# A change to a kernel

A Trainium2 kernel in raw Bass. Each change is traced through the code before it is run; then its result is given, and at the end why.

## The inputs

The reference program's inputs, by name, type and shape:

~~~text
x: float32 [4, 256, 256]
fside_BxSxS_0: float32 [4, 256, 256]
cond_512: float32 [4, 64]
L0_cond_w: float32 [256]
L0_cond_u: float32 [256]
L0_ffn_router: float32 [256, 8]
L0_ffn_w_up_gate: float32 [8, 256, 352]
L0_ffn_w_down: float32 [8, 176, 256]
L0_ffn_shared_w_up_gate: float32 [256, 1408]
L0_ffn_shared_w_down: float32 [704, 256]
L1_cond_w: float32 [256]
L1_cond_u: float32 [256]
L1_ffn_W_up: float32 [256, 256]
L1_ffn_W_down: float32 [256, 256]
L1_ffn_W_gate: float32 [8, 256]
L1_ffn_W_expert: float32 [256, 256]
~~~

## The kernel

This version passes the check below. Parts that the changes do not touch are left out, as marked.

~~~python
from contextlib import ExitStack
import concourse.bass as bass
from concourse import mybir
F32 = mybir.dt.float32
F32R = mybir.dt.float32r
BF16 = mybir.dt.bfloat16
U32 = mybir.dt.uint32
ALU = mybir.AluOpType
ACT = mybir.ActivationFunctionType
AX = mybir.AxisListType
P = 128
B, T, C = 4, 256, 256
CH = C // P
NT = B * T // P
TB = T // P
E, CAP = 8, 320
I, J = 176, 704
IA = 112
IB = I - IA
JC = J // P
JR = J - JC * P
SLOTS = E * CAP
SLOT_TILES = (CAP + P - 1) // P
EXP30 = 10686474581524.463
ROUNDS = ((0, 2), (2, 3), (3, 4))
NCHUNK = JC + 1
L1W = CH * (3 * C + E)
L1X = CH * (2 * C + E)
SPLIT = 1
EARLY_AT = 1
EARLY = 7
FILL = {3: 15, 9: 2}
AHEAD = 5
HIGH_AT = (2, 4)
HOLD = (1, 4)
SILU_FIRST = (2, 3, 4, 5, 7, 8, 9, 12, 13, 14, 18)
TURN_AT = (5, 11, 15)
ROUTE_AT = (5, 12, 15)
RANK_AT = (7, 13, 16)
PLACE_AT = (6, 13, 15)
LOW_AT = (5, 7)
WARM = (4, 2, 3)
FETCH_AT = 34
STEPS = 6
STEPS0 = (4, 1, 1, 2, 0, 0, 0, 2, 1, 4, 0, 1, 2, 0, 0, 0, 0, 0, 0)
STEPS1 = (0, 0, 0, 0, 0, 0, 0, 0, 0, 0, 0, 0, 1, 0, 1, 1, 0, 0, 1, 1, 0, 0, 1, 3, 1, 0, 0, 2, 3, 0, 1, 1, 0, 3, 0, 3, 0, 0, 1, 0, 0, 0, 0)
DOWN_BEHIND = (9, 12, 17)
TAKE_BEHIND = (15, 17, 18)
GATE_AT = (7, 8)
SPREAD = {6: 0, 8: 1, 9: 1, 10: 1, 13: 8, 15: 8}
H0_ON_VECTOR = (0, 3)
Q1_ON_VECTOR = (0, 3)
PADS_AT = (5, 5, 5, 5, 5, 5)
def adaln_ffn(nc, x_cm, x_tm, k_cm, cond, wu, router, sup, sdn, mup, mdn, l1w, out):
    slots_in = nc.dram_tensor("slots_in", (SLOTS, C), F32).ap()
    slots_out = nc.dram_tensor("slots_out", (SLOTS, C), F32).ap()
    with ExitStack() as ctx:
        def sb(name, shape, dt=F32):
            return ctx.enter_context(nc.sbuf_tensor(name, shape, dt))
        def sem(name):
            return ctx.enter_context(nc.semaphore(name))
        def sems(name, n):
            return [sem(f"{name}{i}") for i in range(n)]
        k = sb("k", [P, B, CH, T])
        xc = sb("xc", [P, B, CH, T])
        xt = sb("xt", [P, NT, C])
        ek = sb("ek", [P, B, CH, T])
        ekv = sb("ekv", [P, B, CH, T])
        euk = sb("euk", [P, 2, B, CH, T])
        nf = sb("nf", [P, CH, T])
# ... lines 71 to 88 left out
        turn = sb("turn", [P, CH, P + E])
        sup_s = sb("sup_s", [P, CH * 2 * J])
        sdn_s = sb("sdn_s", [P, NCHUNK, C])
        mup_s = sb("mup_s", [P, E, CH, 2 * I])
        mdn_s = sb("mdn_s", [IA, E, 2, C])
        ident = sb("ident", [P, P])
        before = sb("before", [P, P], BF16)
        ones = sb("ones", [P, P], BF16)
        iota_e = sb("iota_e", [P, E])
        gate_a = sb("gate_a", [P, 2, CAP])
        hid = sb("hid", [P, 2, NCHUNK, T])
        buf = sb("buf", [P, 2, 5, C])
        mup_w = sb("mup_w", [P, 2, 2, CH, 2 * I], F32R)
        bufT = sb("bufT", [P, 2, 2, CH, 2 * CAP], F32R)
        hidm = sb("hidm", [IA, 2, 2, SLOT_TILES * P])
        outb = sb("outb", [P, 2, 3, C])
        zero = outb[:].rearrange("p k r d -> p (k r d)")[:, 0:512]
        got = buf[:].rearrange("p q r d -> p (q r) d")[:, 0:8].rearrange("p (k n) d -> p k n d", k=2)
        got2 = mup_s[:].rearrange("p e c m -> p (e c m)")[:, 0:2 * TB * 2 * C].rearrange("p (k n d) -> p k n d", k=2, n=TB * 2)
        h1, hid1 = (hid[:, i, 0:2 * CH].rearrange("p (k c) t -> p k c t", k=2) for i in range(2))
        l1_r = bufT[:, 0].rearrange("p k c s -> p (k c s)")[:, 0:2 * L1X].rearrange("p (k w) -> p k w", k=2)
        h1_r = bufT[:, 1].rearrange("p k c s -> p (k c s)")[:, 0:4 * CH * T].rearrange("p (q k c t) -> p q k c t", q=2, k=2, c=CH)
        l1_s = htok[:].rearrange("p n d -> p (n d)")[:, 0:L1W]
        lg = sb("lg", [P, NT, E])
        top8 = sb("top8", [P, NT, 8])
        idx8 = sb("idx8", [P, NT, 8], U32)
        oh = sb("oh", [P, 2, NT, E])
        hot = sb("hot", [P, NT, E], BF16)
        ohp = sb("ohp", [P, 2, NT, E])
        pos = sb("pos", [P, 2, NT])
        posc = sb("posc", [P, 2, NT])
        over = sb("over", [P, 2, NT])
        slot = sb("slot", [P, 2, NT])
        valid = sb("valid", [P, 2, NT])
        put_at = sb("put_at", [P, 2, NT], U32)
# ... lines 124 to 128 left out
        dtop1 = sb("dtop1", [P, B, TB])
        dth1 = sb("dth1", [P, B, TB])
        rw = sb("rw", [P, B, 3, TB])
        def bank(name):
            return ctx.enter_context(nc.psum_tensor(name, [P, 512], F32))
        hb = [bank(f"hb{i}") for i in range(3)] + [bank("dk")]
        dn = [bank(f"dn{i}") for i in range(2)]
        tp = [bank(f"tp{i}") for i in range(2)]
        ub = hb[0:3] + dn
        pair = hb[3][:, T:2 * T]
        cap_c, floor_c = (hb[3][:, 2 * B * CH + i:2 * B * CH + i + 1] for i in range(2))
        decay = hb[3][:, 0:2 * B * CH].rearrange("p (l b c) -> p l b c", l=2, b=B)
        shared = [("shared", b, j) for b in range(B) for j in range(NCHUNK)]
        chunks = shared[:(B - 1) * NCHUNK + SPLIT]
        nearly = len(chunks)
        chunks += [("expert", e, j) for e in range(E) for j in range(2)]
        nlate = len(chunks)
        chunks += shared[nearly:]
        nchunks = len(chunks)
        chunk_banks, unit = [], 0
        for u, (kind, _, j) in enumerate(chunks):
            n = 2 if kind == "expert" and j == 0 else 1
            if u < AHEAD:
                chunk_banks.append([u])
                continue
            chunk_banks.append([(unit + i) % 3 for i in range(n)])
            unit += n
        steps0 = [(0, b, i) for b in range(1, B) for i in range(STEPS)]
        steps1 = [(1, b, i) for b in range(B) for i in range(STEPS)]
        plan = []
        for c in range(nchunks + B):
            n0 = STEPS0[c] if c < len(STEPS0) else 0
            n1 = STEPS1[c] if c < len(STEPS1) else 0
            if c == nchunks + B - 1:
                n0, n1 = len(steps0), len(steps1)
            plan.append([steps0.pop(0) for _ in range(n0)] + [steps1.pop(0) for _ in range(n1)])
        def tiles_done(n):
            return CH + n
        def chunk_before(c):
            need = 0
            for b_ in chunk_banks[c]:
                last = max((i for i in range(c) if b_ in chunk_banks[i]), default=-1)
                need = max(need, last + 1)
            return need
        ld_k, ld_x = sems("ld_k", B), sems("ld_x", B)
        ld_small, ld_cond, ld_router = sem("ld_small"), sem("ld_cond"), sem("ld_router")
        ld_sup, ld_sdn, ld_xt = sems("ld_sup", 3), sem("ld_sdn"), sem("ld_xt")
        ld_mup, ld_mdn = sems("ld_mup", E // 2), sem("ld_mdn")
        ld_l1 = sem("ld_l1")
        consts = sem("consts")
        zeroed = sem("zeroed")
        padded = sem("padded")
        capped = sem("capped")
        exp_done = sem("exp_done")
        ek_ready = sems("ek_ready", B)
        euk_ready = sems("euk_ready", B)
# ... lines 185 to 204 left out
        lg_ready = sem("lg_ready")
        den_summed = sem("den_summed")
        paired = sem("paired")
        rden_ready = sem("rden_ready")
        gated = sem("gated")
        hot_ready = sem("hot_ready")
        pos_ready = sem("pos_ready")
        dtop_ready = sem("dtop_ready")
        dth_ready = sem("dth_ready")
        put_ready = sem("put_ready")
        routed = sem("routed")
        up_ready = sem("up_ready")
        silu_ready = sem("silu_ready")
        hid_ready = sem("hid_ready")
        sh_ready = sem("sh_ready")
        sh_taken = sem("sh_taken")
        scattered = sem("scattered")
        ld_head = sems("ld_head", E // 2)
        ld_buf = sems("ld_buf", E // 2)
        btp_ready = sem("btp_ready")
        bufT_high = sem("bufT_high")
        bufT_ready = sem("bufT_ready")
        mup_high = sem("mup_high")
        mup_low = sem("mup_low")
        mo_ready = sem("mo_ready")
# ... lines 230 to 241 left out
        up1_ready = sem("up1_ready")
        hid1_ready = sem("hid1_ready")
        ex_ready = sem("ex_ready")
        dtop1_ready = sem("dtop1_ready")
        dth1_ready = sem("dth1_ready")
        rw_ready = sem("rw_ready")
        ex_taken = sem("ex_taken")
        ex_added = sem("ex_added")
        y_ready = sem("y_ready")
        y_done = sem("y_done")
        stored = sem("stored")
        block = ctx.enter_context(nc.Block())
        def got_of(b, j, i):
            g = got if b < 2 else got2
            return g[:, j, (b % 2) * TB + i]
        def store_expert(sp, e):
            rows = slots_out[e * CAP:(e + 1) * CAP]
            sp.wait_ge(mo_taken, 2 * e + 1)
            sp.dma_start(rows[0:2 * P].rearrange("(r p) d -> p r d", p=P), outb[:, e % 2, 0:2]).then_inc(written[e % 2], 16)
            sp.wait_ge(mo_taken, 2 * (e + 1))
            sp.dma_start(rows[2 * P:CAP], outb[0:CAP - 2 * P, e % 2, 2]).then_inc(written[e % 2], 16)
        @block.sync
        def _(sp):
            sp.dma_start(cond_s[:], cond.unsqueeze(0).to_broadcast([P, B, 64])).then_inc(ld_cond, 16)
            sp.dma_start(k[:, 0], k_cm[:, 0]).then_inc(ld_k[0], 16)
            sp.dma_start(xc[:, 0], x_cm[:, 0]).then_inc(ld_x[0], 16)
            sp.dma_start(turn[:, 0, P:], router[:, 0]).then_inc(ld_router, 16)
            sp.dma_start(turn[:, 1, 0:E], router[:, 1]).then_inc(ld_router, 16)
            for b in range(1, B):
                sp.dma_start(k[:, b], k_cm[:, b]).then_inc(ld_k[b], 16)
            sp.dma_start(xc[:, 1], x_cm[:, 1]).then_inc(ld_x[1], 16)
            for i, (a, z) in enumerate(((0, 1024), (1024, 2048), (2048, 2 * CH * J))):
                sp.dma_start(sup_s[:, a:z], sup[:, a:z]).then_inc(ld_sup[i], 16)
            sp.dma_start(xc[:, 2], x_cm[:, 2]).then_inc(ld_x[2], 16)
            sp.dma_start(sdn_s[:, 0:JC], sdn[0:JC * P].rearrange("(j p) d -> p j d", p=P)).then_inc(ld_sdn, 16)
            sp.dma_start(sdn_s[0:JR, JC], sdn[JC * P:J]).then_inc(ld_sdn, 16)
            sp.dma_start(xc[:, 3], x_cm[:, 3]).then_inc(ld_x[3], 16)
            def load_mup(q):
                sp.dma_start(mup_s[:, 2 * q:2 * q + 2], mup[:, 2 * q:2 * q + 2]).then_inc(ld_mup[q], 16)
# ... lines 281 to 283 left out
            for i in range(10):
                sp.dma_start(slots_in[i * 256:(i + 1) * 256].rearrange("(p r) d -> p (r d)", r=2),
                             zero).then_inc(zeroed, 16)
            sp.dma_start(mdn_s[:, :, 0], mdn[:, 0:IA].rearrange("e i d -> i e d")).then_inc(ld_mdn, 16)
            sp.dma_start(mdn_s[0:IB, :, 1], mdn[:, IA:I].rearrange("e i d -> i e d")).then_inc(ld_mdn, 16)
            for q in range(1, E // 2):
                load_mup(q)
            def load_pair(q):
                if q >= 2:
                    sp.wait_ge(btp_ready, 3 * (q - 1))
                rows = slots_in[q * 2 * CAP:(q + 1) * 2 * CAP].rearrange("(r p) d -> p r d", p=P)
                sp.dma_start(buf[:, q % 2, 0:2], rows[:, 0:2]).then_inc(ld_head[q], 16)
                sp.dma_start(buf[:, q % 2, 2:], rows[:, 2:]).then_inc(ld_buf[q], 16)
# ... lines 297 to 310 left out
        def _(pool):
# ... lines 312 to 325 left out
            def values(b):
                pool.wait_ge(ek_ready[b], 1)
                nc.gpsimd.tensor_tensor(ekv[:, b], ek[:, b], k[:, b], ALU.mult).then_inc(ekv_ready, 1)
            def bonus(l, b):
                n = l * B + b
                if l == 0:
                    pool.wait_ge(euk_ready[b], 1)
                else:
                    pool.wait_ge(capped, b + 1)
                if 2 <= n < B + 2:
                    pool.wait_ge(h0_ready[n - 2], CH if n == 2 else 1)
                elif n >= B + 2:
                    pool.wait_ge(q1_ready, n - 1 - B)
                nc.gpsimd.tensor_tensor(euv[:, n % 2], euk[:, l, b], k[:, b], ALU.mult).then_inc(euv_ready, 1)
            def first_half(c):
                pool.wait_ge(euv_ready, 1)
                pool.wait_ge(bwd_done, 2 * c + 1)
                nc.gpsimd.tensor_tensor(euk[:, 0, 0, c], euk[:, 0, 0, c], df[:, c], ALU.add).then_inc(den_summed, 1)
                pool.wait_ge(bwd_done, 2 * c + 2)
                nc.gpsimd.tensor_tensor(euv[:, 0, c], euv[:, 0, c], nf[:, c], ALU.add).then_inc(num_ready[0], 1)
                pool.wait_ge(num_ready[0], c + 1)
                pool.wait_ge(gate_ready, 1)
                nc.gpsimd.tensor_tensor(euv[:, 0, c], euv[:, 0, c], xc[:, 0, c], ALU.mult).then_inc(gated, 1)
            def denominator(l, b):
                n = l * B + b
                pool.wait_ge(euv_ready, n + 1)
                pool.wait_ge(bwd_done, 4 * n + CH)
                nc.gpsimd.tensor_tensor(euk[:, l, b], euk[:, l, b], df[:], ALU.add).then_inc(den_summed, 1)
            def numerator(l, b):
                n = l * B + b
                pool.wait_ge(bwd_done, 4 * (n + 1))
                if n in HOLD:
                    pool.wait_ge(paired, n)
                nc.gpsimd.tensor_tensor(euv[:, n % 2], euv[:, n % 2], nf[:], ALU.add).then_inc(num_ready[n], 1)
            def gate_num(b):
                pool.wait_ge(num_ready[b], 1)
                pool.wait_ge(gate_ready, b + 1)
                nc.gpsimd.tensor_tensor(euv[:, b % 2], euv[:, b % 2], xc[:, b], ALU.mult).then_inc(gated, 1)
            def hidden0(b):
                pool.wait_ge(gated, tiles_done(b))
                pool.wait_ge(rden_ready, tiles_done(b))
                nc.gpsimd.tensor_tensor(xc[:, b], euv[:, b % 2], rden[:], ALU.mult).then_inc(h0_ready[b], 1)
            def base1(b):
                pool.wait_ge(num_ready[B + b], 1)
                pool.wait_ge(rden_ready, tiles_done(B + b))
                nc.gpsimd.tensor_tensor(euk[:, 1, b], euv[:, b % 2], rden[:], ALU.mult).then_inc(q1_ready, 1)
            def scatter(n):
                for j in range(2):
                    nc.gpsimd.indirect_dma_start(
                        out=slots_in, out_offset=bass.IndirectOffsetOnAxis(ap=put_at[:, j, n:n + 1], axis=0),
                        in_=htok[:, n], in_offset=None, bounds_check=SLOTS - 1, oob_is_err=False).then_inc(scattered, 16)
            spread = [0]
            def scatter_behind(step):
                while spread[0] < SPREAD.get(step, 0):
                    for r, (b0, b1) in enumerate(ROUNDS):
                        if spread[0] == b0 * TB:
                            if r == 0:
                                pool.wait_ge(zeroed, 160)
                            pool.wait_ge(put_ready, r + 1)
                            pool.wait_ge(htok_ready, b1 * TB)
                    scatter(spread[0])
                    spread[0] += 1
            pads = (hid[JR:P, :, JC], sdn_s[JR:P, JC], hidm[IB:IA, :, 1], mdn_s[IB:IA, :, 1], hidm[0:IB, :, 1, CAP:], hidm[:, :, 0, CAP:])
            def pads_behind(step):
                for i, pad in enumerate(pads):
                    if PADS_AT[i] == step:
                        nc.gpsimd.memset(pad, 0.0).then_inc(padded, 1)
                        pool.wait_ge(padded, i + 1)
            def low_mup(e):
                pool.wait_ge(mup_high, e + 1)
                nc.gpsimd.tensor_tensor(mup_w[:, e % 2, 1], mup_s[:, e], mup_w[:, e % 2, 0].bitcast(F32), ALU.subtract).then_inc(mup_low, 1)
            def lows_behind(step):
                for e, at in enumerate(LOW_AT):
                    if at == step:
                        low_mup(e)
# ... lines 401 to 427 left out
            def behind_steps(c):
                for l, b, step in plan[c]:
                    if l == 1 and step == 0:
                        bonus(1, b)
                    elif l == 1 and step == 2:
                        denominator(1, b)
                    elif l == 1 and step == 3:
                        numerator(1, b)
                    elif l == 1 and step == 5 and b not in Q1_ON_VECTOR:
                        base1(b)
# ... lines 438 to 449 left out
            def gather(b):
                if b == 2:
                    pool.wait_ge(up_ready, nlate)
                for i in range(TB):
                    for j in range(2):
                        nc.gpsimd.indirect_dma_start(
                            out=got_of(b, j, i), out_offset=None, in_=slots_out,
                            in_offset=bass.IndirectOffsetOnAxis(ap=get_at[:, j, b * TB + i:b * TB + i + 1], axis=0)).then_inc(gathered[b][i], 16)
            def add_expert(b):
                for i in range(TB):
                    n = b * TB + i
                    pool.wait_ge(ex_taken, n + 1)
                    nc.gpsimd.tensor_tensor(xt[:, n], gate_a[:, i, 0:C], xt[:, n], ALU.add).then_inc(ex_added, 1)
            gather(0)
            for c in range(nlate + 1, nchunks):
# ... lines 465 to 475 left out
        def _(act):
# ... lines 477 to 483 left out
            def exp_k(b):
                act.wait_ge(ld_k[b], 16)
                nc.scalar.activation(ek[:, b], k[:, b], ACT.Exp).then_inc(exp_k_done, 1)
            def exp_uk0(b):
                for c in range(CH):
                    nc.scalar.activation(euk[:, 0, b, c], k[:, b, c], ACT.Exp, bias=wu_s[:, 2, c:c + 1]).then_inc(exp_u_done, 1)
            def exp_uk1(b):
                for c in range(CH):
                    nc.scalar.activation(euk[:, 1, b, c], k[:, b, c], ACT.Exp, bias=wu_s[:, 3, c:c + 1]).then_inc(exp1_done, 1)
            def gate_x(b):
                act.wait_ge(ld_x[b], 16)
                nc.scalar.activation(xc[:, b], xc[:, b], ACT.Tanh, scale=0.5).then_inc(tanh_done, 1)
                act.wait_ge(tanh_done, b + 1)
                if b == 0:
                    act.wait_ge(oscale_ready, 1)
                nc.scalar.activation(xc[:, b], xc[:, b], ACT.Identity, bias=oscale[:, b:b + 1], scale=oscale[:, b:b + 1]).then_inc(gate_ready, 1)
            def scale_fwd(l, b, part):
                fwd, dst = ((df, gd), (nf, gn))[part]
                for c in range(CH):
                    n = 4 * (l * B + b) + CH * part + c + 1
                    act.wait_ge(fwd_done, n)
                    if n > 4:
                        act.wait_ge(bwd_done, 4 if n <= 8 else n - 4)
                    nc.scalar.activation(dst[:, c, 0:T - 1], fwd[:, c, 0:T - 1], ACT.Copy,
                                         scale=gain[:, l, b, c:c + 1]).then_inc(scaled, 1)
            def scales(c):
                for l, b, step in plan[c]:
                    if step < 2 and c > 0:
                        scale_fwd(l, b, step)
            exp_k(0)
# ... lines 514 to 522 left out
                    exp_k(b + 1)
            for b in range(B):
                exp_uk1(b)
            nc.scalar.activation(spare[:], zsum[:], ACT.Silu).then_inc(silu_loaded, 1)
            def turned(b):
                act.wait_ge(htp_ready, b + 1)
                for i in range(TB):
                    rows = tp[i][:, 0:2 * (P + E)].rearrange("p (c d) -> p c d", d=P + E)[:, :, 0:P]
                    nc.scalar.copy(htok[:, b * TB + i].rearrange("p (c d) -> p c d", d=P), rows).then_inc(htok_ready, 1)
                for i in range(TB):
                    nc.scalar.copy(lg[:, b * TB + i], tp[i][:, P:P + E]).then_inc(lg_ready, 1)
            def silu(c):
                act.wait_ge(up_ready, c + 1)
                if c >= 2:
                    act.wait_ge(hid_ready, c - 1)
                bank0 = ub[chunk_banks[c][0]]
                kind, _, j = chunks[c]
                if kind == "shared":
                    if j < JC:
                        src, dst = bank0[:, 0:T], gate_a[:, c % 2, 0:T]
                    else:
                        src, dst = bank0[P - JR:P, 0:T], gate_a[0:JR, c % 2, 0:T]
                elif j == 0:
                    src, dst = bank0[0:IA, 0:CAP], gate_a[0:IA, c % 2]
                else:
                    src, dst = bank0[P - IB:P, 0:CAP], gate_a[0:IB, c % 2]
                nc.scalar.activation(dst, src, ACT.Silu).then_inc(silu_ready, 1)
            def take_bufT(t):
                q, i = divmod(t, 3)
                act.wait_ge(btp_ready, t + 1)
                n = min(2, 5 - 2 * i)
                dst = bufT[:, q % 2, 0, :, 2 * i * P:(2 * i + n) * P]
                src = tp[t % 2][:, 0:n * CH * P].rearrange("p (c s) -> p c s", c=CH)
                nc.scalar.copy(dst, src).then_inc(bufT_high, 1)
            def high_mup(e):
                act.wait_ge(ld_mup[e // 2], 16)
                if e >= 2:
                    act.wait_ge(up_ready, nearly + 2 * (e - 1))
                nc.scalar.copy(mup_w[:, e % 2, 0], mup_s[:, e]).then_inc(mup_high, 1)
            def take_out(e):
                if e >= 2:
                    act.wait_ge(written[e % 2], 32 * (e // 2))
                act.wait_ge(mo_ready, 2 * e + 1)
                nc.scalar.copy(outb[:, e % 2, 0:2], dn[0][:].rearrange("p (r d) -> p r d", r=2)).then_inc(mo_taken, 1)
                act.wait_ge(mo_ready, 2 * e + 2)
                nc.scalar.copy(outb[0:CAP - 2 * P, e % 2, 2], dn[1][0:CAP - 2 * P, 0:C]).then_inc(mo_taken, 1)
            if STEPS0[0] >= 1:
                scale_fwd(0, 1, 0)
            turned(0)
# ... lines 572 to 592 left out
            for e in range(E + 1):
# ... lines 594 to 609 left out
                if e == E - 2:
                    act.wait_ge(ld_l1, 16)
                    act.wait_ge(up_ready, nearly + 2 * (E - 2))
                    nc.scalar.copy(l1_r[:, 0], l1_s[:, 0:L1X]).then_inc(l1_high, 1)
            for c in range(nlate, nchunks):
                scales(c)
                silu(c)
            def tanh_x1(b):
                act.wait_ge(x1T_ready, b + 1)
                if b >= 2:
                    act.wait_ge(ex_ready, b - 1)
                nc.scalar.activation(h1[:, b % 2], tp[b % 2][:].rearrange("p (c t) -> p c t", c=CH), ACT.Tanh, scale=0.5).then_inc(tanh1_done, 1)
            def high_h1(b):
                act.wait_ge(h1_gated, CH * (b + 1))
                act.wait_ge(up_ready, nlate)
                if b >= 3:
                    act.wait_ge(ex_ready, b - 1)
                nc.scalar.copy(h1_r[:, b % 2, 0], h1[:, b % 2]).then_inc(h1_high, 1)
            tanh_x1(0)
            act.wait_ge(halfo_ready, 1)
            for b in range(B):
# ... lines 631 to 641 left out
                if 1 <= b < B - 1:
# ... lines 643 to 650 left out
                    for i in range(TB):
                        if b >= 2:
                            act.wait_ge(ex_added, (b - 2) * TB + i + 1)
                        nc.scalar.activation(gate_a[:, i, 0:C], hb[2 + i][:, 0:C], ACT.Copy, scale=rw[:, b, 2, i:i + 1]).then_inc(ex_taken, 1)
        @block.vector
        def _(v):
            ticks = [0]
            def tick(ins):
                ticks[0] += 1
                ins.then_inc(vec, 1)
                return ticks[0]
            def after(n):
                v.wait_ge(vec, n)
# ... lines 664 to 675 left out
            def halves():
                v.wait_ge(oscale_ready, 1)
                tick(nc.vector.tensor_scalar(minus[:], oscale[:], -0.5, None, ALU.mult))
                nc.vector.tensor_scalar(halfo[:], oscale[:], 0.5, None, ALU.mult).then_inc(halfo_ready, 1)
                v.wait_ge(halfo_ready, 1)
            def forward(src, fwd, l, b):
                for c in range(CH):
                    d = decay[:, l, b, c:c + 1].to_broadcast([P, T])
                    nc.vector.tensor_tensor_scan(fwd[:, c], d, src[:, b, c], 0.0, ALU.mult, ALU.add).then_inc(fwd_done, 1)
            def backward(both, gained, l, b, first):
                for c in range(CH):
                    v.wait_ge(scaled, first + c)
                    d = decay[:, l, b, c:c + 1].to_broadcast([P, T - 1])
                    nc.vector.tensor_tensor_scan(rev(both[:, c, 0:T - 1]), d, rev(gained[:, c, 0:T - 1]), both[:, c, T - 1:T],
                                                 ALU.mult, ALU.add).then_inc(bwd_done, 1)
            v.wait_ge(bounds, 2)
            def cap_euk1(b):
                v.wait_ge(exp1_done, CH * (b + 1))
                nc.vector.tensor_tensor(euk[:, 1, b], euk[:, 1, b], cap_c.unsqueeze(2).to_broadcast([P, CH, T]), ALU.min).then_inc(capped, 1)
            def cap_ek(b):
                v.wait_ge(exp_k_done, b + 1)
                nc.vector.tensor_tensor(ek[:, b], ek[:, b], cap_c.unsqueeze(2).to_broadcast([P, CH, T]), ALU.min).then_inc(ek_ready[b], 1)
            def cap_euk0(b):
                v.wait_ge(exp_u_done, CH * (b + 1))
                nc.vector.tensor_tensor(euk[:, 0, b], euk[:, 0, b], cap_c.unsqueeze(2).to_broadcast([P, CH, T]), ALU.min).then_inc(euk_ready[b], 1)
            def wkv(l, b, step):
# ... lines 702 to 707 left out
                elif step == 1:
                    v.wait_ge(ekv_ready, b + 1)
                    v.wait_ge(num_ready[n - 1], CH if n == 1 else 1)
                    forward(ekv, nf, l, b)
                    if l == 0 and b + 1 < B:
# ... lines 713 to 721 left out
                elif step == 4:
                    v.wait_ge(den_summed, tiles_done(n))
                    after(tick(nc.vector.tensor_tensor(pair, eu[:, 1], floor_c.to_broadcast([P, T]), ALU.max)))
                    nc.vector.scalar_tensor_tensor(out=pair, in0=eu[:, 0], scalar=1e-8, in1=pair, op0=ALU.max, op1=ALU.mult).then_inc(paired, 1)
                    v.wait_ge(paired, n)
                    after(tick(nc.vector.reciprocal(pair, pair)))
                else:
# ... lines 729 to 732 left out
                    nc.vector.scalar_tensor_tensor(out=rden[:], in0=eu[:, ::-1], scalar=1e-8, in1=pair.unsqueeze(1).to_broadcast([P, CH, T]),
                                                   op0=ALU.max, op1=ALU.mult).then_inc(rden_ready, 1)
                    if l == 0 and b in H0_ON_VECTOR:
                        v.wait_ge(rden_ready, tiles_done(n))
                        v.wait_ge(gated, tiles_done(b))
                        nc.vector.tensor_tensor(xc[:, b], euv[:, b % 2], rden[:], ALU.mult).then_inc(h0_ready[b], 1)
                        v.wait_ge(h0_ready[b], 1)
                    if l == 1 and b in Q1_ON_VECTOR:
# ... lines 741 to 744 left out
            def first_tile():
# ... lines 746 to 751 left out
                for c in range(CH):
# ... lines 753 to 760 left out
                    v.wait_ge(den_summed, c + 1)
                    after(tick(nc.vector.tensor_tensor(pair, eu, floor_c.to_broadcast([P, T]), ALU.max)))
                    nc.vector.reciprocal(rden[:, c], pair).then_inc(rden_ready, 1)
                    if c == 1:
                        cap_euk0(1)
                    v.wait_ge(rden_ready, c + 1)
                    v.wait_ge(gated, c + 1)
                    nc.vector.tensor_tensor(xc[:, 0, c], euv[:, 0, c], rden[:, c], ALU.mult).then_inc(h0_ready[0], 1)
                v.wait_ge(h0_ready[0], CH)
            def hidden(c):
                v.wait_ge(silu_ready, c + 1)
                banks = [ub[i] for i in chunk_banks[c]]
                kind, b, j = chunks[c]
                if kind == "shared":
                    if b >= 2:
                        v.wait_ge(sh_ready, b - 1)
                    if j < JC:
                        up, g, dst = banks[0][:, T:2 * T], gate_a[:, c % 2, 0:T], hid[:, b % 2, j]
                    else:
                        up, g, dst = banks[0][0:JR, 0:T], gate_a[0:JR, c % 2, 0:T], hid[0:JR, b % 2, j]
                else:
                    e = b
                    if e >= 2:
                        v.wait_ge(mo_ready, 2 * (e - 1))
                    if j == 0:
                        up, g, dst = banks[1][0:IA, 0:CAP], gate_a[0:IA, c % 2], hidm[:, e % 2, 0, 0:CAP]
                    else:
                        up, g, dst = banks[0][0:IB, 0:CAP], gate_a[0:IB, c % 2], hidm[0:IB, e % 2, 1, 0:CAP]
                nc.vector.tensor_tensor(dst, up, g, ALU.mult).then_inc(hid_ready, 1)
            def low_bufT(t):
                q, i = divmod(t, 3)
                v.wait_ge(bufT_high, t + 1)
                n = min(2, 5 - 2 * i)
                at = slice(2 * i * P, (2 * i + n) * P)
                src = tp[t % 2][:, 0:n * CH * P].rearrange("p (c s) -> p c s", c=CH)
                nc.vector.tensor_tensor(bufT[:, q % 2, 1, :, at], src, bufT[:, q % 2, 0, :, at].bitcast(F32),
                                        ALU.subtract).then_inc(bufT_ready, 1)
            def take_shared(b):
                v.wait_ge(sh_ready, b + 1)
                if b == 0:
                    v.wait_ge(ld_xt, 16)
                t = xt[:, b * TB:(b + 1) * TB]
                nc.vector.tensor_tensor(t, dn[b % 2][:].rearrange("p (n d) -> p n d", n=TB), t, ALU.add).then_inc(sh_taken, 1)
# ... lines 804 to 833 left out
            def fetch():
                tick(nc.vector.tensor_scalar(posc[:], pos[:], float(CAP - 1), None, ALU.min))
                after(tick(nc.vector.tensor_scalar(valid[:], pos[:], float(CAP), None, ALU.is_lt)))
                tick(nc.vector.scalar_tensor_tensor(out=get_at[:], in0=idx8[:, :, 0:2].rearrange("p n j -> p j n"), scalar=float(CAP), in1=posc[:],
                                                    op0=ALU.mult, op1=ALU.add))
                v.wait_ge(dth_ready, len(ROUNDS))
                tick(nc.vector.tensor_scalar(cw[:, 0], dth[:], 0.5, 0.5, ALU.mult, ALU.add))
                after(tick(nc.vector.tensor_scalar(cw[:, 1], dth[:], -0.5, 0.5, ALU.mult, ALU.add)))
                nc.vector.tensor_tensor(cw[:], cw[:], valid[:], ALU.mult).then_inc(routed, 1)
# ... lines 843 to 886 left out
            def gate_x1(b):
                v.wait_ge(tanh1_done, b + 1)
                v.wait_ge(q1_ready, b + 1)
                for c in range(CH):
                    nc.vector.scalar_tensor_tensor(out=h1[:, b % 2, c], in0=h1[:, b % 2, c], scalar=1.0, in1=euk[:, 1, b, c],
                                                   op0=ALU.add, op1=ALU.mult).then_inc(h1_gated, 1)
# ... lines 893 to 897 left out
            for b in range(B):
# ... lines 899 to 918 left out
                if direct:
                    v.wait_ge(rw_ready, 1 if b == 0 else 4 * (B - 2) + 2)
                    for i in range(TB):
                        n_ = b * TB + i
# ... lines 923 to 927 left out
                for i in range(TB):
                    n_ = b * TB + i
                    if direct:
                        v.wait_ge(ex_taken, n_ + 1)
                    else:
                        v.wait_ge(ex_added, n_ - TB + 1)
                    v.wait_ge(y_ready, n_ + 1)
                    nc.vector.tensor_tensor(xt[:, n_], dn[i][:, 0:C], xt[:, n_], ALU.add).then_inc(y_done, 1)
        @block.tensor
        def _(pe):
            def mm(dst, w, m, first, last):
                return nc.tensor.matmul(dst, w, m, start=first, stop=last)
            def first_products():
                for c in range(CH):
                    pe.wait_ge(h0_ready[0], c + 1)
                    for i in range(TB):
                        at = c * P
                        last = nc.tensor.matmul(tp[i][:, at:at + P + E], xc[:, 0, c, i * P:(i + 1) * P], turn[:, c],
                                                start=c == 0, stop=c == CH - 1, skip_group_check=True)
                    if c == CH - 1:
                        last.then_inc(htp_ready, 1)
                    for u in range(AHEAD):
                        if c == 0:
                            pe.wait_ge(ld_sup[u // 2], 16)
                        for half in range(2):
                            at = u * CH * 2 * P + c * 2 * P + half * P
                            last = nc.tensor.matmul(ub[u][:, half * T:half * T + T], sup_s[:, at:at + P], xc[:, 0, c],
                                                    start=c == 0 and half == 0, stop=c == CH - 1, skip_group_check=True)
                        if c == CH - 1:
                            last.then_inc(up_ready, 1)
            def idle_products(n, bank_):
                for _ in range(n):
                    mm(bank_[:, 0:T], ident[:], k[:, 0, 0], True, True)
            def turn_rows(b):
                pe.wait_ge(h0_ready[b], 1)
                if b >= 1:
                    pe.wait_ge(lg_ready, b * TB)
                for r in range(1, len(ROUNDS)):
                    if b == ROUNDS[r][0]:
                        pe.wait_ge(put_ready, r)
                for i in range(TB):
                    for c in range(CH):
                        at = c * P
                        last = nc.tensor.matmul(tp[i][:, at:at + P + E], xc[:, b, c, i * P:(i + 1) * P], turn[:, c],
                                                start=c == 0, stop=c == CH - 1, skip_group_check=True)
                last.then_inc(htp_ready, 1)
            def shared_up(u):
                _, b, j = chunks[u]
                if b == 0 and j % 2 == 0:
                    pe.wait_ge(ld_sup[j // 2], 16)
                if chunk_before(u):
                    pe.wait_ge(hid_ready, chunk_before(u))
                bank_ = ub[chunk_banks[u][0]]
                for half in range(2 if j < JC else 1):
                    for c in range(CH):
                        wcols = 2 * P if j < JC else 2 * JR
                        at = j * CH * 2 * P + c * wcols + half * P
                        last = mm(bank_[:, half * T:half * T + T], sup_s[:, at:at + P], xc[:, b, c], c == 0, c == CH - 1)
                last.then_inc(up_ready, 1)
            def shared_down(b, tiles=range(TB)):
                if b == 0:
                    pe.wait_ge(ld_sdn, 32)
                    pe.wait_ge(padded, 6)
                last_chunk = chunks.index(("shared", b, JC))
                pe.wait_ge(hid_ready, last_chunk)
                if b >= 2:
                    pe.wait_ge(sh_taken, b - 1)
                if b == B - 1:
                    pe.wait_ge(mo_taken, 2 * E)
                for i in tiles:
                    for j in range(NCHUNK):
                        if j == JC and i == 0:
                            pe.wait_ge(hid_ready, last_chunk + 1)
                        last = mm(dn[b % 2][:, i * C:(i + 1) * C], hid[:, b % 2, j, i * P:(i + 1) * P], sdn_s[:, j],
                                  j == 0, j == NCHUNK - 1)
                if i == TB - 1:
                    last.then_inc(sh_ready, 1)
            def ranks(r):
                b0, b1 = ROUNDS[r]
                n0, n1 = b0 * TB, b1 * TB
                pe.wait_ge(hot_ready, r + 1)
                pe.wait_ge(lg_ready, b1 * TB)
                mm(tp[0][:, n0 * E:n1 * E], before[:], hot[:, n0:n1], True, n1 == 1)
                for n in range(n1 - 1):
                    lo = max(n + 1, n0)
                    last = mm(tp[0][:, lo * E:n1 * E], ones[:], hot[:, n:n + 1].to_broadcast([P, n1 - lo, E]), False, n == n1 - 2)
                last.then_inc(pos_ready, 1)
            pe.wait_ge(consts, 7 + E)
# ... lines 1016 to 1019 left out
            for u in range(nearly):
                if u in FILL:
                    pe.wait_ge(lg_ready, TB * (1 + sum(at < u for at in TURN_AT)))
                    idle_products(FILL[u], tp[1])
                if u in TURN_AT:
# ... lines 1025 to 1027 left out
                for r in range(len(ROUNDS)):
                    if u == RANK_AT[r]:
                        ranks(r)
                if u in DOWN_BEHIND:
                    shared_down(DOWN_BEHIND.index(u))
            def slots_T(t):
                q, i = divmod(t, 3)
                if i < 2:
                    pe.wait_ge((ld_head, ld_buf)[i][q], 16)
                if t >= 2:
                    pe.wait_ge(bufT_ready, t - 1)
                else:
                    pe.wait_ge(put_ready, len(ROUNDS))
                n = min(2, 5 - 2 * i)
                for c in range(CH):
                    for k_ in range(n):
                        at = (c * n + k_) * P
                        last = nc.tensor.transpose(tp[t % 2][:, at:at + P], buf[:, q % 2, 2 * i + k_, c * P:(c + 1) * P], ident[:])
                last.then_inc(btp_ready, 1)
            def expert_up(e):
                pe.wait_ge(mup_low, e + 1)
                pe.wait_ge(bufT_ready, 3 * (e // 2) + 2 + e % 2)
                for j in range(2):
                    u = nearly + 2 * e + j
                    pe.wait_ge(hid_ready, chunk_before(u))
                    for half in range(2 - j):
                        at, m = (half * IA, IA) if j == 0 else (2 * IA, 2 * IB)
                        dst = ub[chunk_banks[u][half]][0:m, 0:CAP]
                        for c in range(CH):
                            w = mup_w[:, e % 2, 0, c, at:at + m], mup_w[:, e % 2, 1, c, at:at + m]
                            x_ = [bufT[:, (e // 2) % 2, part, c, (e % 2) * CAP:(e % 2 + 1) * CAP] for part in range(2)]
                            mm(dst, w[0], x_[0], c == 0, False)
                            mm(dst, w[0], x_[1], False, False)
                            last = mm(dst, w[1], x_[0], False, c == CH - 1)
                    last.then_inc(up_ready, 1)
            def expert_down(e):
                if e == 0:
                    pe.wait_ge(sh_taken, B - 1)
                    pe.wait_ge(ld_mdn, 32)
                pe.wait_ge(hid_ready, nearly + 2 * e + 2)
                for r in range(SLOT_TILES):
                    if e >= 1 and r != 1:
                        pe.wait_ge(mo_taken, 2 * (e - 1) + (1 if r == 0 else 2))
                    for j in range(2):
                        last = mm(dn[r // 2][:, (r % 2) * C:(r % 2 + 1) * C], hidm[:, e % 2, j, r * P:(r + 1) * P],
                                  mdn_s[:, e, j], j == 0, j == 1)
                    if r >= 1:
                        last.then_inc(mo_ready, 1)
            pe.wait_ge(sh_taken, 2)
            idle_products(WARM[0], dn[1])
            for t in range(3):
                slots_T(t)
# ... lines 1080 to 1095 left out
            def turn_x1(b):
                if b >= 2:
                    pe.wait_ge(tanh1_done, b - 1)
                for i in range(TB):
                    pe.wait_ge(x1_ready, b * TB + i + 1)
                    for c in range(CH):
                        last = nc.tensor.transpose(tp[b % 2][:, c * T + i * P:c * T + (i + 1) * P], xt[:, b * TB + i, c * P:(c + 1) * P], ident[:])
                last.then_inc(x1T_ready, 1)
# ... lines 1104 to 1152 left out
def rev(a):
    return a[:, ::-1]
# ... lines 1155 to 1158 left out
    def channels(a):
        return a.transpose(2, 0, 1).reshape(CH, P, B, T).transpose(1, 2, 0, 3)
    def rows(w):
        return w.reshape(CH, P, -1).transpose(1, 0, 2)
# ... lines 1163 to 1182 left out
def kernel(**inputs):
    import numpy as np
    import concourse.bacc as bacc
    from concourse.bass_utils import run_bass_kernel_spmd
    arrays = {n: np.ascontiguousarray(a) for n, a in _lay_out(**{n: np.asarray(a) for n, a in inputs.items()}).items()}
    nc = bacc.Bacc("TRN2", target_bir_lowering=False, num_devices=1)
    args = {n: nc.dram_tensor(n, a.shape, F32, kind="ExternalInput").ap() for n, a in arrays.items()}
    out = nc.dram_tensor("out", (B * T, C), F32, kind="ExternalOutput").ap()
    adaln_ffn(nc, **args, out=out)
    r = run_bass_kernel_spmd(nc, [arrays], core_ids=[0])
    return r.results[0]["out"].reshape(B, T, C)
~~~

## The check

Each version is built for the chip and then run in the instruction-level simulator with its race detector on. The run must end, and the outputs must be finite and agree with the reference within bounds. A version can fail by a data race, a semaphore race, a deadlock, NaN or inf, wrong values, a read of memory that it has not written, or a refusal by the build. The simulator fills memory that was never written with NaN and refuses most reads of bytes that still belong to an earlier tile.

## Change 1, to the kernel above

~~~diff
--- before.py
+++ after.py
@@ -24,32 +24,34 @@
 EXP30 = 10686474581524.463
 ROUNDS = ((0, 2), (2, 3), (3, 4))
 NCHUNK = JC + 1
+UNITS = ((0, 1), (2, 3), (4,), (5,))
+NU = len(UNITS)
 L1W = CH * (3 * C + E)
 L1X = CH * (2 * C + E)
 SPLIT = 1
 EARLY_AT = 1
 EARLY = 7
-FILL = {3: 15, 9: 2}
-AHEAD = 5
-HIGH_AT = (2, 4)
-HOLD = (1, 4)
-SILU_FIRST = (2, 3, 4, 5, 7, 8, 9, 12, 13, 14, 18)
-TURN_AT = (5, 11, 15)
-ROUTE_AT = (5, 12, 15)
-RANK_AT = (7, 13, 16)
-PLACE_AT = (6, 13, 15)
-LOW_AT = (5, 7)
-WARM = (4, 2, 3)
-FETCH_AT = 34
+FILL = {1: 7, 4: 7}
+AHEAD = 3
+HIGH_AT = (1, 6)
+HOLD = (1, 6)
+SILU_FIRST = (0, 1, 3, 4, 5, 8, 9, 10, 11, 12)
+TURN_AT = (4, 7, 9)
+ROUTE_AT = (4, 7, 9)
+RANK_AT = (4, 8, 10)
+PLACE_AT = (5, 8, 9)
+LOW_AT = (7, 8)
+WARM = (5, 2, 3)
+FETCH_AT = 28
 STEPS = 6
-STEPS0 = (4, 1, 1, 2, 0, 0, 0, 2, 1, 4, 0, 1, 2, 0, 0, 0, 0, 0, 0)
-STEPS1 = (0, 0, 0, 0, 0, 0, 0, 0, 0, 0, 0, 0, 1, 0, 1, 1, 0, 0, 1, 1, 0, 0, 1, 3, 1, 0, 0, 2, 3, 0, 1, 1, 0, 3, 0, 3, 0, 0, 1, 0, 0, 0, 0)
-DOWN_BEHIND = (9, 12, 17)
-TAKE_BEHIND = (15, 17, 18)
-GATE_AT = (7, 8)
-SPREAD = {6: 0, 8: 1, 9: 1, 10: 1, 13: 8, 15: 8}
+STEPS0 = (7, 2, 0, 0, 0, 6, 1, 0, 2, 0, 0, 0, 0)
+STEPS1 = (0, 0, 0, 0, 0, 0, 0, 0, 1, 1, 0, 0, 2, 1, 0, 0, 0, 3, 2, 0, 2, 0, 3, 0, 1, 1, 0, 2, 0, 3, 1, 0, 1, 0, 0, 0, 0)
+DOWN_BEHIND = (6, 9, 12)
+TAKE_BEHIND = (9, 10, 12)
+GATE_AT = (4, 5)
+SPREAD = {5: 0, 8: 0, 10: 2, 11: 8, 13: 8, 14: 8, 15: 8}
 H0_ON_VECTOR = (0, 3)
-Q1_ON_VECTOR = (0, 3)
+Q1_ON_VECTOR = (2, 3)
 PADS_AT = (5, 5, 5, 5, 5, 5)
 def adaln_ffn(nc, x_cm, x_tm, k_cm, cond, wu, router, sup, sdn, mup, mdn, l1w, out):
     slots_in = nc.dram_tensor("slots_in", (SLOTS, C), F32).ap()
@@ -108,6 +110,7 @@
         h1, hid1 = (hid[:, i, 0:2 * CH].rearrange("p (k c) t -> p k c t", k=2) for i in range(2))
         l1_r = bufT[:, 0].rearrange("p k c s -> p (k c s)")[:, 0:2 * L1X].rearrange("p (k w) -> p k w", k=2)
         h1_r = bufT[:, 1].rearrange("p k c s -> p (k c s)")[:, 0:4 * CH * T].rearrange("p (q k c t) -> p q k c t", q=2, k=2, c=CH)
+        spare_out = outb[:].rearrange("p k r d -> p (k r d)")[:, 2 * T:6 * T].rearrange("p (k t) -> p k t", k=2)
         l1_s = htok[:].rearrange("p n d -> p (n d)")[:, 0:L1W]
         lg = sb("lg", [P, NT, E])
         top8 = sb("top8", [P, NT, 8])
@@ -138,8 +141,8 @@
         pair = hb[3][:, T:2 * T]
         cap_c, floor_c = (hb[3][:, 2 * B * CH + i:2 * B * CH + i + 1] for i in range(2))
         decay = hb[3][:, 0:2 * B * CH].rearrange("p (l b c) -> p l b c", l=2, b=B)
-        shared = [("shared", b, j) for b in range(B) for j in range(NCHUNK)]
-        chunks = shared[:(B - 1) * NCHUNK + SPLIT]
+        shared = [("shared", b, js) for b in range(B) for js in UNITS]
+        chunks = shared[:(B - 1) * NU + SPLIT]
         nearly = len(chunks)
         chunks += [("expert", e, j) for e in range(E) for j in range(2)]
         nlate = len(chunks)
@@ -147,9 +150,9 @@
         nchunks = len(chunks)
         chunk_banks, unit = [], 0
         for u, (kind, _, j) in enumerate(chunks):
-            n = 2 if kind == "expert" and j == 0 else 1
+            n = 2 if j in (0, (0, 1), (2, 3)) else 1
             if u < AHEAD:
-                chunk_banks.append([u])
+                chunk_banks.append([2 * u + i for i in range(n)])
                 continue
             chunk_banks.append([(unit + i) % 3 for i in range(n)])
             unit += n
@@ -164,12 +167,14 @@
             plan.append([steps0.pop(0) for _ in range(n0)] + [steps1.pop(0) for _ in range(n1)])
         def tiles_done(n):
             return CH + n
-        def chunk_before(c):
-            need = 0
-            for b_ in chunk_banks[c]:
-                last = max((i for i in range(c) if b_ in chunk_banks[i]), default=-1)
-                need = max(need, last + 1)
-            return need
+        pairs_up_to = [sum(kind == "shared" and len(j) == 2 for kind, _, j in chunks[:c + 1]) for c in range(nchunks)]
+        def bank_free(pe, c, i):
+            b_ = chunk_banks[c][i]
+            last = max((u for u in range(c) if b_ in chunk_banks[u]), default=-1)
+            if last >= 0 and len(chunk_banks[last]) == 2 and chunk_banks[last][0] == b_:
+                pe.wait_ge(silu_ready, last + 1)
+            elif last >= 0:
+                pe.wait_ge(hid_ready, last + 1)
         ld_k, ld_x = sems("ld_k", B), sems("ld_x", B)
         ld_small, ld_cond, ld_router = sem("ld_small"), sem("ld_cond"), sem("ld_router")
         ld_sup, ld_sdn, ld_xt = sems("ld_sup", 3), sem("ld_sdn"), sem("ld_xt")
@@ -214,6 +219,7 @@
         put_ready = sem("put_ready")
         routed = sem("routed")
         up_ready = sem("up_ready")
+        gates_up = sem("gates_up")
         silu_ready = sem("silu_ready")
         hid_ready = sem("hid_ready")
         sh_ready = sem("sh_ready")
@@ -251,6 +257,8 @@
         y_done = sem("y_done")
         stored = sem("stored")
         block = ctx.enter_context(nc.Block())
+        def pair_gates(c):
+            return spare_out[:, c % 2] if c < nearly else ekv[:, 0].rearrange("p c t -> p (c t)")
         def got_of(b, j, i):
             g = got if b < 2 else got2
             return g[:, j, (b % 2) * TB + i]
@@ -532,20 +540,25 @@
                 for i in range(TB):
                     nc.scalar.copy(lg[:, b * TB + i], tp[i][:, P:P + E]).then_inc(lg_ready, 1)
             def silu(c):
-                act.wait_ge(up_ready, c + 1)
+                kind, _, j = chunks[c]
+                if kind == "shared" and len(j) == 2:
+                    act.wait_ge(gates_up, pairs_up_to[c])
+                else:
+                    act.wait_ge(up_ready, c + 1)
                 if c >= 2:
                     act.wait_ge(hid_ready, c - 1)
                 bank0 = ub[chunk_banks[c][0]]
-                kind, _, j = chunks[c]
                 if kind == "shared":
-                    if j < JC:
+                    if len(j) == 2:
+                        src, dst = bank0[:], pair_gates(c)
+                    elif j[0] < JC:
                         src, dst = bank0[:, 0:T], gate_a[:, c % 2, 0:T]
                     else:
                         src, dst = bank0[P - JR:P, 0:T], gate_a[0:JR, c % 2, 0:T]
                 elif j == 0:
-                    src, dst = bank0[0:IA, 0:CAP], gate_a[0:IA, c % 2]
+                    src, dst = bank0[0:IA, 0:CAP], gate_a[0:IA, c % 2, 0:CAP]
                 else:
-                    src, dst = bank0[P - IB:P, 0:CAP], gate_a[0:IB, c % 2]
+                    src, dst = bank0[P - IB:P, 0:CAP], gate_a[0:IB, c % 2, 0:CAP]
                 nc.scalar.activation(dst, src, ACT.Silu).then_inc(silu_ready, 1)
             def take_bufT(t):
                 q, i = divmod(t, 3)
@@ -774,18 +787,21 @@
                 if kind == "shared":
                     if b >= 2:
                         v.wait_ge(sh_ready, b - 1)
-                    if j < JC:
-                        up, g, dst = banks[0][:, T:2 * T], gate_a[:, c % 2, 0:T], hid[:, b % 2, j]
+                    if len(j) == 2:
+                        v.wait_ge(up_ready, c + 1)
+                        up, g, dst = banks[1][:], pair_gates(c), hid[:, b % 2, j[0]:j[0] + 2].rearrange("p j t -> p (j t)")
+                    elif j[0] < JC:
+                        up, g, dst = banks[0][:, T:2 * T], gate_a[:, c % 2, 0:T], hid[:, b % 2, j[0]]
                     else:
-                        up, g, dst = banks[0][0:JR, 0:T], gate_a[0:JR, c % 2, 0:T], hid[0:JR, b % 2, j]
+                        up, g, dst = banks[0][0:JR, 0:T], gate_a[0:JR, c % 2, 0:T], hid[0:JR, b % 2, JC]
                 else:
                     e = b
                     if e >= 2:
                         v.wait_ge(mo_ready, 2 * (e - 1))
                     if j == 0:
-                        up, g, dst = banks[1][0:IA, 0:CAP], gate_a[0:IA, c % 2], hidm[:, e % 2, 0, 0:CAP]
+                        up, g, dst = banks[1][0:IA, 0:CAP], gate_a[0:IA, c % 2, 0:CAP], hidm[:, e % 2, 0, 0:CAP]
                     else:
-                        up, g, dst = banks[0][0:IB, 0:CAP], gate_a[0:IB, c % 2], hidm[0:IB, e % 2, 1, 0:CAP]
+                        up, g, dst = banks[0][0:IB, 0:CAP], gate_a[0:IB, c % 2, 0:CAP], hidm[0:IB, e % 2, 1, 0:CAP]
                 nc.vector.tensor_tensor(dst, up, g, ALU.mult).then_inc(hid_ready, 1)
             def low_bufT(t):
                 q, i = divmod(t, 3)
@@ -946,13 +962,17 @@
                                                 start=c == 0, stop=c == CH - 1, skip_group_check=True)
                     if c == CH - 1:
                         last.then_inc(htp_ready, 1)
-                    for u in range(AHEAD):
+                    for u, js in enumerate(UNITS[:AHEAD]):
                         if c == 0:
-                            pe.wait_ge(ld_sup[u // 2], 16)
+                            pe.wait_ge(ld_sup[u], 16)
                         for half in range(2):
-                            at = u * CH * 2 * P + c * 2 * P + half * P
-                            last = nc.tensor.matmul(ub[u][:, half * T:half * T + T], sup_s[:, at:at + P], xc[:, 0, c],
-                                                    start=c == 0 and half == 0, stop=c == CH - 1, skip_group_check=True)
+                            for i, j in enumerate(js):
+                                at = j * CH * 2 * P + c * 2 * P + half * P
+                                n = half * len(js) + i
+                                last = nc.tensor.matmul(ub[2 * u + n // 2][:, n % 2 * T:n % 2 * T + T], sup_s[:, at:at + P], xc[:, 0, c],
+                                                        start=c == 0 and n % 2 == 0, stop=c == CH - 1, skip_group_check=True)
+                            if c == CH - 1 and half == 0 and len(js) == 2:
+                                last.then_inc(gates_up, 1)
                         if c == CH - 1:
                             last.then_inc(up_ready, 1)
             def idle_products(n, bank_):
@@ -972,23 +992,25 @@
                                                 start=c == 0, stop=c == CH - 1, skip_group_check=True)
                 last.then_inc(htp_ready, 1)
             def shared_up(u):
-                _, b, j = chunks[u]
-                if b == 0 and j % 2 == 0:
-                    pe.wait_ge(ld_sup[j // 2], 16)
-                if chunk_before(u):
-                    pe.wait_ge(hid_ready, chunk_before(u))
-                bank_ = ub[chunk_banks[u][0]]
-                for half in range(2 if j < JC else 1):
-                    for c in range(CH):
-                        wcols = 2 * P if j < JC else 2 * JR
-                        at = j * CH * 2 * P + c * wcols + half * P
-                        last = mm(bank_[:, half * T:half * T + T], sup_s[:, at:at + P], xc[:, b, c], c == 0, c == CH - 1)
+                _, b, js = chunks[u]
+                for half in range(2 if js[0] < JC else 1):
+                    if half < len(chunk_banks[u]):
+                        bank_free(pe, u, half)
+                    for i, j in enumerate(js):
+                        n = half * len(js) + i
+                        dst = ub[chunk_banks[u][n // 2]][:, n % 2 * T:n % 2 * T + T]
+                        for c in range(CH):
+                            wcols = 2 * P if j < JC else 2 * JR
+                            at = j * CH * 2 * P + c * wcols + half * P
+                            last = mm(dst, sup_s[:, at:at + P], xc[:, b, c], c == 0, c == CH - 1)
+                    if half == 0 and len(js) == 2:
+                        last.then_inc(gates_up, 1)
                 last.then_inc(up_ready, 1)
             def shared_down(b, tiles=range(TB)):
                 if b == 0:
                     pe.wait_ge(ld_sdn, 32)
                     pe.wait_ge(padded, 6)
-                last_chunk = chunks.index(("shared", b, JC))
+                last_chunk = chunks.index(("shared", b, UNITS[-1]))
                 pe.wait_ge(hid_ready, last_chunk)
                 if b >= 2:
                     pe.wait_ge(sh_taken, b - 1)
@@ -1049,8 +1071,8 @@
                 pe.wait_ge(bufT_ready, 3 * (e // 2) + 2 + e % 2)
                 for j in range(2):
                     u = nearly + 2 * e + j
-                    pe.wait_ge(hid_ready, chunk_before(u))
                     for half in range(2 - j):
+                        bank_free(pe, u, half)
                         at, m = (half * IA, IA) if j == 0 else (2 * IA, 2 * IB)
                         dst = ub[chunk_banks[u][half]][0:m, 0:CAP]
                         for c in range(CH):
~~~

### Trace

**Step 1: the hunks in order.**
- Constants: `UNITS = ((0, 1), (2, 3), (4,), (5,))`, `NU = 4`; schedule tuples rewritten; `AHEAD` 5 to 3; `HOLD` (1, 6); `Q1_ON_VECTOR` (2, 3).
- `spare_out`: a view of `outb`, floats 512 to 1536, two slots of 512.
- `chunks`: shared entries carry a tuple; `chunk_banks` gives pairs two banks.
- `chunk_before` goes; `pairs_up_to` and `bank_free` (waits on `silu_ready` or `hid_ready`) come.
- New semaphore `gates_up`; `pair_gates` returns `spare_out` or `ekv[:, 0]`.
- `silu`, `hidden`: 512-wide operands for pairs.
- `first_products`, `shared_up`, `shared_down`, `expert_up`: new placement and waits.

**Step 2: chunk numbering.** `nearly` = 3*4+1 = 13, `nlate` = 29, `nchunks` = 32. The ahead chunks get banks [0,1], [2,3], [4], which is exactly the five entries of `ub`. Then c3 [0], c4 [1,2], c5 [0,1], c6 [2], c7 [0], c8 [1,2], c9 [0,1], c10 [2], c11 [0], c12 [1,2]. Experts repeat [0,1], [2] from c13 to c28. Late chunks are c29 [0,1], c30 [2], c31 [0]. `j in (0, (0, 1), (2, 3))` is false for expert j=1 and for `(4,)`.

**Step 3: does `first_products` start each bank correctly?** For u=0, n=0 starts ub[0], n=1 follows without start; n=2 starts ub[1], n=3 follows. For u=2, js=(4,), n=0 starts ub[4] and half 1 is n=1 in columns T. The start clears the written bits of the bank, so the unstarted neighbour overwrites and then accumulates at c=1, as the Trainium skill's PSUM page gives for groups sharing a bank on disjoint columns. Weights: `j * 512 + c * 256 + half * 128`; `ld_sup[0]` covers j 0 and 1, `[1]` covers 2 and 3, `[2]` covers 4 and 5. The wait removed from `shared_up` is therefore already met for chunk 3.

**Step 4: can a bank be overwritten under a reader?** In a pair, silu reads bank 0 whole and `hidden` reads `banks[1][:]`. c3 reuses bank 0: last user c0, first bank, so `silu_ready` 1. c4: bank 1 is c0's second, `hid_ready` 1; bank 2 is c1's first, `silu_ready` 2. c6 reuses bank 2, c4's second: `hid_ready` 5. c13: bank 0 after single c11, `hid_ready` 12; bank 1 is c12's first, `silu_ready` 13. c14 bank 2: `hid_ready` 13. c29: bank 0 was c27's gate, `silu_ready` 28; bank 1 `hid_ready` 28. c31 bank 0: `silu_ready` 30. A single chunk's `hidden` waits on its silu, so `hid_ready` covers both readers. Engines stay on different banks.

**Step 5: `gates_up`.** Only the tensor engine raises it, once per pair, on the last gate matmul. `pairs_up_to` is 1, 2 for c0, c1, 3 for c4, 8 for c29. `hidden` adds `v.wait_ge(up_ready, c + 1)`, which is needed since silu no longer implies the up half. No count is missing.

**Step 6: the gate buffers.** `zero` is floats 0 to 512 of `outb`; `spare_out` starts at 512, so the zeroing DMAs do not meet it. Slot c%2 is reused after `act.wait_ge(hid_ready, c - 1)`, so `hidden(c-2)` has ended. The last early pair, c12, uses floats 512 to 1024; `take_out(0)` writes there only after `mo_ready`, and `expert_down(0)` waits `hid_ready` 15. c29 writes `ekv[:, 0]`, whose last printed reader is the layer-1 scan of b=0 at c9; silu(29) waits `hid_ready` 28, from a much later instruction of that same queue. Who else touches `ekv` is partly left out.

**Step 7: operand shapes.** `hid[:, b % 2, j0:j0+2]` flattens to 512, as do both inputs; one input is PSUM. ScalarE's PSUM source is fp32, one bank. `gate_a[..., 0:CAP]` equals the old slice.

**Step 8: does the routing schedule close a cycle?** PE at u=4 has `turn_rows(1)`, then up, then `ranks(0)`; the placement of turn and up is in left-out lines 1025-1027. `turn_rows(2)` at 7 waits `put_ready` 1, placed at 5 after rank 4. `turn_rows(3)` at 9 waits `put_ready` 2, placed at 8; rank 8 needs only `hid_ready` 7 for c8's banks. `place(2)` at 9 waits rank 10, which needs `hid_ready` 9, that is `hidden(8)`, and the `shared_down(1)` at 9 needs 8. Route and place share index 9 as they shared 15 before, with route's order left out. No printed cycle.

**Step 9: down products.** `shared_down(0)` at 6 waits `hid_ready` 3 then 4 and `padded` 6 (pads at 5). It writes dn[0], which c1's `hidden` has read by `hid_ready` 2. b=1 at 9 writes dn[1] after c2. b=2 at 12 waits `sh_taken` 1, taken at 9. `hidden(12)` waits `sh_ready` 2, given at u=9. Scatters reach 8 at step 13.

**Step 10: recurrence steps.** STEPS0 cumulates 7, 9, 15 at c5, 16, 18 at c8: h0[2] at c5, h0[3] at c8, both before turns 7 and 9. Gates at 4 and 5 precede them. Seven steps at c=0 include (0, 2, 0), which `scales` skips by `c > 0`; its `scale_fwd` would have to stand in left-out lines 572-592. The visible guard `if STEPS0[0] >= 1` shows that code follows this constant, but the rest cannot be settled.

**Step 11: layer 1.** STEPS1 sums to 24. n=6 has step 3 at c24 and step 4 at c25, so `HOLD` 6 makes Pool wait for `paired` 6. Step 4 needs `den_summed`, which Pool issues earlier, so the wait is not circular in itself. Where `low_mup(6)` stands is left out; its `high_mup(6)` needs `ld_mup[3]` and up of expert 4 (c22). The last step falls at c32, past `nchunks`, inside the planned range of 36. For `Q1_ON_VECTOR` (2, 3), `base1(0)` on Pool reads `rden`; the Vector wait before n=5 overwrites it is in lines 729-732. `bonus` waits `q1_ready` 1 and 2 for n=6 and 7.

**Step 12: weighing.** No printed line yields a fault. The riskiest new access is the early release of gate banks and the late write to `ekv[:, 0]`; `bank_free` with `silu_ready` closes the first, `act.wait_ge(hid_ready, c - 1)` the second. Residual risk is a deadlock in the retuned schedule through left-out lines, above all the seventh step at c=0. The forecast is a pass.

Verdict before the run: it passes the check (chance of passing: 77 in 100).

### Result

The version deadlocked.

~~~text
DeadlockException: Deadlock detected!
simulate(): machine quiescent with 12 timeline(s) still parked — deadlock:
  Core 0: DVE waits for ACT, ACT waits for DVE.
  Core 0: DVE is stuck at I-957 (TensorScalarPtr, kernel.py:702): scaled (Sem152) is 10 and must be >= 11. ACT I-531 (Activation, kernel.py:515) would add 1, but comes 1 instruction after I-530, where ACT is stuck; 19 more instructions would add to it.
  Core 0: ACT is stuck at I-530 (EventSemaphore, just before kernel.py:515): fwd_done (Sem151) is 12 and must be >= 13. DVE I-973 (TensorScalarPtr, kernel.py:697) would add 1, but comes 9 instructions after I-957, where DVE is stuck; 19 more instructions would add to it.
  Core 0: SP is stuck at I-87 (DMACopy, kernel.py:303): scattered (Sem182) is 0 and must be >= 256. PL I-249 (DMACopy, kernel.py:382) would add 16, but comes 9 instructions after I-234, where PL is stuck; 15 more instru
~~~

## Trying a fix

Step 10 names it: `(0, 2, 0)` at c=0 is skipped. ACT's `scaled` 9 and 10 then likely come from `(0, 2, 1)`; DVE waits for 11, ACT for `fwd_done` 13. Moving that seventh step to c=1 lets `scales(1)` issue both parts in order.

~~~diff
--- before.py
+++ after.py
@@ -45,5 +45,5 @@
 FETCH_AT = 28
 STEPS = 6
-STEPS0 = (7, 2, 0, 0, 0, 6, 1, 0, 2, 0, 0, 0, 0)
+STEPS0 = (6, 3, 0, 0, 0, 6, 1, 0, 2, 0, 0, 0, 0)
 STEPS1 = (0, 0, 0, 0, 0, 0, 0, 0, 1, 1, 0, 0, 2, 1, 0, 0, 0, 3, 2, 0, 2, 0, 3, 0, 1, 1, 0, 2, 0, 3, 1, 0, 1, 0, 0, 0, 0)
 DOWN_BEHIND = (6, 9, 12)
~~~

The sum stays 18 and all steps after `(0, 2, 0)` keep their place. ACT should now raise `scaled` 9 and 10 from `df`, then 11 and 12 from `nf`, as the backward scans expect, which restores all 32 counts. The risks are a left-out line that ties Pool or Vector work to the step at c=0, and a second deadlock later in the retuned schedule. Neither shows in printed code, so a pass is likely. Chance of passing: 84 in 100.

The patched version failed with a data race.

~~~text
PsumBankConflict: PSUM bank conflict (core 0): PE WRITE(dk) and the earlier DVE READ(dk) both use PSUM bank 3, partitions 0-31, and nothing orders them: the earlier instruction is DVE instruction #226 and engine PE is only synchronized with DVE instructions through #224. Two engines may not access one 2048-byte PSUM bank within the same 32-partition quadrant at the same time, reads included and whether or not their bytes overlap (here partitions 0-127 on DVE and 0-127 on PE): the bank is one single-ported RAM per partition and the hardware does not arbitrate. On trn2 the NEFF runs to completion and NRT reports TRAINIUM_NC_ERROR_TYPE_PSUM_COLLISION (NRT_EXEC_COMPLETED_WITH_ERR, code 1004), a colliding read can return corrupted data and a colliding Activation or DVE write is mostly dropped; measured for every pairing of a PE write, an Activation read or write and a DVE read or write in one block, clean across quadrants and across banks. Order the two with a semaphore wait, or put them on different banks. (neuron-cc's scheduler fences such pairs, in a pass concourse does not run; Tile s
~~~

### A second try, on top of the first

The first cure held: the run gets past `scaled` 11, and a fault that the deadlock hid now shows. PE writes bank `dk`, which is `hb[3]`, while DVE #226 still reads it; PE is ordered only behind #224. `dk` holds `decay` and `pair`. Likely the write is a layer-1 product into `hb[2 + i]`. Summing the change's `STEPS1` gives 22 steps up to c=29, step 4 of b=3 at c=30, and the last, `(1, 3, 5)`, at c=32, past `nchunks` = 32. That step reads `pair`. Before the change the last step stood at 38 of 40 chunks, so `hidden(39)` came after it. A repair can put a later `hid_ready` behind this read. At c=30, `hidden(31)` follows it, and `shared_down(3)` waits for `hid_ready` 32. An added PE wait could close a cycle.

~~~diff
--- before.py
+++ after.py
@@ -46,5 +46,5 @@
 STEPS = 6
 STEPS0 = (6, 3, 0, 0, 0, 6, 1, 0, 2, 0, 0, 0, 0)
-STEPS1 = (0, 0, 0, 0, 0, 0, 0, 0, 1, 1, 0, 0, 2, 1, 0, 0, 0, 3, 2, 0, 2, 0, 3, 0, 1, 1, 0, 2, 0, 3, 1, 0, 1, 0, 0, 0, 0)
+STEPS1 = (0, 0, 0, 0, 0, 0, 0, 0, 1, 1, 0, 0, 2, 1, 0, 0, 0, 3, 2, 0, 2, 0, 3, 0, 1, 1, 0, 2, 0, 3, 2, 0, 0, 0, 0, 0, 0)
 DOWN_BEHIND = (6, 9, 12)
 TAKE_BEHIND = (9, 10, 12)
~~~

The sum stays 24. The last step needs Pool's denominator and numerator of b=3, both at c=29, so c=30 asks for nothing later. Its read of `pair` now precedes `hidden(31)`, whose count PE waits for before the last down product. The risk is that the write to `dk` stands before that wait in left-out lines, or that #226 is another reader. A third hidden fault is possible too; a pass is somewhat more likely than not. Chance of passing: 70 in 100.

The patched version passed the check.

The patched version passes; it was not run on a chip. The first run shows the deadlock gone, and the second shows the bank conflict gone as well. It fits a cure of both faults, by order rather than added waits, and gives up the planned places of two steps. That no left-out line of ACT scales `(0, 2, 0)` at c=0 is inferred from the counts in the message and from the first patch. That #226 is step 5, that PE's write is a layer-1 product, and that `hidden(31)` follows the steps of c=30 rest on left-out lines.

## Why change 1 failed

The first rule is the code's count: each tile owes `scaled` four, and `backward` trusts the total, not which part was scaled. A tile's missing first part is thus made up by its second, and the wait fails only later. Before the change `STEPS0[0] = 4` kept `plan[0]` within (0, 1). A chip would hang too: the Trainium skill's hang page lists an unsatisfiable set of semaphore waits as a cause.

The second rule is the Trainium skill's, on its PSUM page: two engines on one bank and quadrant need a semaphore between them, reads included, even where the bytes differ. `pair` keeps `dk` in use until the last recurrence step, and `hb[2 + i]` likely hands that bank to PE in layer 1. The shared chunks' `hid_ready`, as far as the printed waits and the second patch show, covered the step only while it stood before the last chunk. The change cut `nchunks` from 40 to 32 and put the step behind the last one. On a chip this is a collision, not a hang.

The trace in hindsight. Step 10 found that `(0, 2, 0)` falls at c=0, "which `scales` skips by `c > 0`", and then stopped at "the rest cannot be settled". Step 12 named it the main residual risk yet still forecast a pass. The old `plan[0]` needed two scalings, one of them printed as `scale_fwd(0, 1, 0)`; the change needed a third, and its diff adds none on ACT. The guard `if STEPS0[0] >= 1` was no support, since it covers that one call.

Step 11 had the second fault in hand: "The last step falls at c32, past `nchunks`, inside the planned range of 36". It asked whether the step is issued, not which PE wait still comes after it, and step 4 checked the banks of `ub` without `dk`, so its "Engines stay on different banks" is false for `dk`. Setting 38 of 40 beside 32 of 32 would have raised the question. The patched version puts the step back before the last chunk. The chunk numbering of step 2 and the counts of step 4 for the banks of `ub` hold.

To carry over. When a schedule constant moves a step into an iteration that the partner engine's loop skips or handles by special case, list both engines' issues for that iteration and count the shared semaphore on each side through the whole tile, since the next wait can still be met and the wait fail only later. When it moves a step past the last chunk, ask which wait still orders the step's bank before its next user.
